# Re-timing the steps that share the scan phase's `prep_ps` bank, and thinning the waits between them

A Trainium2 kernel in raw Bass, reviewed for correctness before it was run.

## The reference

~~~python
import numpy as np
import jax
import jax.numpy as jnp
def _softmax(x, axis=-1):
    return jax.nn.softmax(x, axis=axis)
def _gelu(x):
    return jax.nn.gelu(x, approximate=True)
def _silu(x):
    return jax.nn.silu(x)
def _sigmoid(x):
    return jax.nn.sigmoid(x)
def _layernorm(x, axis=-1, eps=1e-05):
    m = jnp.mean(x, axis=axis, keepdims=True)
    v = jnp.var(x, axis=axis, keepdims=True)
    return (x - m) / jnp.sqrt(v + eps)
def _scatter_add(tgt, idx, src, axis=0):
    return tgt.at[idx].add(src)
def _segment_sum(src, seg, n):
    return jax.ops.segment_sum(src, seg, n)
kernel_name = 'mk_conv_seq_d2_conv_nchw192_r2_9e36c9'
def setup_inputs(seed: int=0):
    np.random.seed(seed)
    _w = jnp.asarray
    def _rec_inputs():
        import jax
        import jax.numpy as jnp
        _gk = jax.random.key(seed)
        x = -0.0002221 + 1 * jax.random.normal(jax.random.fold_in(_gk, 1), (8, 96, 64, 64), jnp.float32)
        return x
    x = _rec_inputs()
    def _L0_conv_setup():
        import jax, jax.numpy as jnp
        import numpy as np
        B, C, H, W = (8, 96, 64, 64)
        K = 17
        PAD = K // 2
        HID = max(C // 4, 32)
        BN_EPS = 1e-05
        def _bn(x, g, b, m, v):
            scale = (g / jnp.sqrt(v + BN_EPS))[None, :, None, None]
            shift = (b - m * g / jnp.sqrt(v + BN_EPS))[None, :, None, None]
            return x * scale + shift
        key = jax.random.key(seed)
        ks = jax.random.split(key, 12)
        x = jax.random.normal(ks[0], (B, C, H, W), dtype=jnp.float32)
        plk_filter = jax.random.normal(ks[1], (C, 1, K, K), dtype=jnp.float32) * 0.05
        bn1_gamma = jnp.ones((C,), jnp.float32)
        bn1_beta = jnp.zeros((C,), jnp.float32)
        bn1_mean = jax.random.normal(ks[2], (C,), dtype=jnp.float32) * 0.1
        bn1_var = jax.random.uniform(ks[3], (C,), jnp.float32, 0.5, 1.5)
        pw_weight = jax.random.normal(ks[4], (C, C), dtype=jnp.float32) * 0.05
        bn2_gamma = jnp.ones((C,), jnp.float32)
        bn2_beta = jnp.zeros((C,), jnp.float32)
        bn2_mean = jax.random.normal(ks[5], (C,), dtype=jnp.float32) * 0.1
        bn2_var = jax.random.uniform(ks[6], (C,), jnp.float32, 0.5, 1.5)
        se_w1 = jax.random.normal(ks[7], (HID, C), dtype=jnp.float32) * 0.05
        se_b1 = jnp.zeros((HID,), jnp.float32)
        se_w2 = jax.random.normal(ks[8], (C, HID), dtype=jnp.float32) * 0.05
        se_b2 = jnp.zeros((C,), jnp.float32)
        gamma = jnp.ones((1,), jnp.float32) * 0.1
        return {'x': x, 'plk_filter': plk_filter, 'bn1_gamma': bn1_gamma, 'bn1_beta': bn1_beta, 'bn1_mean': bn1_mean, 'bn1_var': bn1_var, 'pw_weight': pw_weight, 'bn2_gamma': bn2_gamma, 'bn2_beta': bn2_beta, 'bn2_mean': bn2_mean, 'bn2_var': bn2_var, 'se_w1': se_w1, 'se_b1': se_b1, 'se_w2': se_w2, 'se_b2': se_b2, 'gamma': gamma}
    _L0_conv_all = _L0_conv_setup()
    _L0_conv_in = {k: v for k, v in _L0_conv_all.items() if k in ('plk_filter', 'bn1_gamma', 'bn1_beta', 'bn1_mean', 'bn1_var', 'pw_weight', 'bn2_gamma', 'bn2_beta', 'bn2_mean', 'bn2_var', 'se_w1', 'se_b1', 'se_w2', 'se_b2', 'gamma')}
    del _L0_conv_all
    def _L1_conv_setup():
        import jax, jax.numpy as jnp
        import numpy as np
        DIM = 96
        D_STATE = 16
        D_CONV = 4
        EXPAND = 2
        D_INNER = EXPAND * DIM
        DT_RANK = DIM // 16
        def _silu(x):
            return x * jax.nn.sigmoid(x)
        def _causal_conv(x, w, b):
            L = x.shape[1]
            xp = jnp.pad(x, ((0, 0), (D_CONV - 1, 0), (0, 0)))
            y = sum((xp[:, k:k + L, :] * w[:, k] for k in range(D_CONV)))
            return y + b
        def _selective_scan(x, dt, Bm, Cm, A, D):
            Bsz, L, di = x.shape
            ds = A.shape[1]
            def step(h, inp):
                x_t, dt_t, B_t, C_t = inp
                dA = jnp.exp(dt_t[:, :, None] * A)
                h = dA * h + dt_t[:, :, None] * B_t[:, None, :] * x_t[:, :, None]
                y = jnp.einsum('bds,bs->bd', h, C_t)
                return (h, y)
            h0 = jnp.zeros((Bsz, di, ds), x.dtype)
            xs = (jnp.swapaxes(x, 0, 1), jnp.swapaxes(dt, 0, 1), jnp.swapaxes(Bm, 0, 1), jnp.swapaxes(Cm, 0, 1))
            _, ys = jax.lax.scan(step, h0, xs)
            return jnp.swapaxes(ys, 0, 1) + x * D
        def _mamba(x_seq, W_in, conv_w, conv_b, W_xproj, W_dt, b_dt, A_log, D, W_out):
            xz = x_seq @ W_in
            x, z = (xz[..., :D_INNER], xz[..., D_INNER:])
            x = _silu(_causal_conv(x, conv_w, conv_b))
            proj = x @ W_xproj
            dt = jax.nn.softplus(proj[..., :DT_RANK] @ W_dt + b_dt)
            Bm = proj[..., DT_RANK:DT_RANK + D_STATE]
            Cm = proj[..., DT_RANK + D_STATE:]
            A = -jnp.exp(A_log)
            y = _selective_scan(x, dt, Bm, Cm, A, D)
            return y * _silu(z) @ W_out
        key = jax.random.key(seed)
        ks = jax.random.split(key, 8)
        B, C, H, W = (4, DIM, 32, 32)
        x = jax.random.normal(ks[0], (B, C, H, W), dtype=jnp.float32)
        s_in = 1.0 / np.sqrt(DIM)
        s_xp = 1.0 / np.sqrt(D_INNER)
        s_dt = 1.0 / np.sqrt(DT_RANK)
        params = {'x': x, 'ln_g': jnp.ones((DIM,), jnp.float32), 'ln_b': jnp.zeros((DIM,), jnp.float32), 'W_in': jax.random.normal(ks[1], (DIM, 2 * D_INNER), jnp.float32) * s_in, 'conv_w': jax.random.normal(ks[2], (D_INNER, D_CONV), jnp.float32) * 0.5, 'conv_b': jnp.zeros((D_INNER,), jnp.float32), 'W_xproj': jax.random.normal(ks[3], (D_INNER, DT_RANK + 2 * D_STATE), jnp.float32) * s_xp, 'W_dt': jax.random.normal(ks[4], (DT_RANK, D_INNER), jnp.float32) * s_dt, 'b_dt': jax.random.normal(ks[5], (D_INNER,), jnp.float32) * 0.5 - 4.0, 'A_log': jnp.log(jnp.broadcast_to(jnp.arange(1, D_STATE + 1, dtype=jnp.float32), (D_INNER, D_STATE))) + 0.0, 'D': jnp.ones((D_INNER,), jnp.float32), 'W_out': jax.random.normal(ks[6], (D_INNER, DIM), jnp.float32) * s_xp}
        return params
    _L1_conv_all = _L1_conv_setup()
    _L1_conv_in = {k: v for k, v in _L1_conv_all.items() if k in ('ln_g', 'ln_b', 'W_in', 'conv_w', 'conv_b', 'W_xproj', 'W_dt', 'b_dt', 'A_log', 'D', 'W_out')}
    del _L1_conv_all
    return {'x': x, 'L0_conv_plk_filter': _L0_conv_in['plk_filter'], 'L0_conv_bn1_gamma': _L0_conv_in['bn1_gamma'], 'L0_conv_bn1_beta': _L0_conv_in['bn1_beta'], 'L0_conv_bn1_mean': _L0_conv_in['bn1_mean'], 'L0_conv_bn1_var': _L0_conv_in['bn1_var'], 'L0_conv_pw_weight': _L0_conv_in['pw_weight'], 'L0_conv_bn2_gamma': _L0_conv_in['bn2_gamma'], 'L0_conv_bn2_beta': _L0_conv_in['bn2_beta'], 'L0_conv_bn2_mean': _L0_conv_in['bn2_mean'], 'L0_conv_bn2_var': _L0_conv_in['bn2_var'], 'L0_conv_se_w1': _L0_conv_in['se_w1'], 'L0_conv_se_b1': _L0_conv_in['se_b1'], 'L0_conv_se_w2': _L0_conv_in['se_w2'], 'L0_conv_se_b2': _L0_conv_in['se_b2'], 'L0_conv_gamma': _L0_conv_in['gamma'], 'L1_conv_ln_g': _L1_conv_in['ln_g'], 'L1_conv_ln_b': _L1_conv_in['ln_b'], 'L1_conv_W_in': _L1_conv_in['W_in'], 'L1_conv_conv_w': _L1_conv_in['conv_w'], 'L1_conv_conv_b': _L1_conv_in['conv_b'], 'L1_conv_W_xproj': _L1_conv_in['W_xproj'], 'L1_conv_W_dt': _L1_conv_in['W_dt'], 'L1_conv_b_dt': _L1_conv_in['b_dt'], 'L1_conv_A_log': _L1_conv_in['A_log'], 'L1_conv_D': _L1_conv_in['D'], 'L1_conv_W_out': _L1_conv_in['W_out']}
def reference(x, L0_conv_plk_filter, L0_conv_bn1_gamma, L0_conv_bn1_beta, L0_conv_bn1_mean, L0_conv_bn1_var, L0_conv_pw_weight, L0_conv_bn2_gamma, L0_conv_bn2_beta, L0_conv_bn2_mean, L0_conv_bn2_var, L0_conv_se_w1, L0_conv_se_b1, L0_conv_se_w2, L0_conv_se_b2, L0_conv_gamma, L1_conv_ln_g, L1_conv_ln_b, L1_conv_W_in, L1_conv_conv_w, L1_conv_conv_b, L1_conv_W_xproj, L1_conv_W_dt, L1_conv_b_dt, L1_conv_A_log, L1_conv_D, L1_conv_W_out):
    import jax
    import jax.numpy as jnp
    def _L0_conv_ref(x, plk_filter, bn1_gamma, bn1_beta, bn1_mean, bn1_var, pw_weight, bn2_gamma, bn2_beta, bn2_mean, bn2_var, se_w1, se_b1, se_w2, se_b2, gamma):
        import jax, jax.numpy as jnp
        import numpy as np
        B, C, H, W = (8, 96, 64, 64)
        K = 17
        PAD = K // 2
        HID = max(C // 4, 32)
        BN_EPS = 1e-05
        def _bn(x, g, b, m, v):
            scale = (g / jnp.sqrt(v + BN_EPS))[None, :, None, None]
            shift = (b - m * g / jnp.sqrt(v + BN_EPS))[None, :, None, None]
            return x * scale + shift
        residual = x
        h = _bn(x, bn1_gamma, bn1_beta, bn1_mean, bn1_var)
        h = jax.lax.conv_general_dilated(h, plk_filter, window_strides=(1, 1), padding=[(PAD, PAD), (PAD, PAD)], dimension_numbers=('NCHW', 'OIHW', 'NCHW'), feature_group_count=C)
        h = jnp.einsum('bchw,dc->bdhw', h, pw_weight)
        h = _bn(h, bn2_gamma, bn2_beta, bn2_mean, bn2_var)
        h = jax.nn.gelu(h, approximate=False)
        p = h.mean(axis=(2, 3))
        a = jax.nn.relu(p @ se_w1.T + se_b1)
        a = jax.nn.sigmoid(a @ se_w2.T + se_b2)
        h = h * a[:, :, None, None]
        return residual + gamma * h
    def _L1_conv_ref(x, ln_g, ln_b, W_in, conv_w, conv_b, W_xproj, W_dt, b_dt, A_log, D, W_out):
        import jax, jax.numpy as jnp
        import numpy as np
        DIM = 96
        D_STATE = 16
        D_CONV = 4
        EXPAND = 2
        D_INNER = EXPAND * DIM
        DT_RANK = DIM // 16
        def _silu(x):
            return x * jax.nn.sigmoid(x)
        def _causal_conv(x, w, b):
            L = x.shape[1]
            xp = jnp.pad(x, ((0, 0), (D_CONV - 1, 0), (0, 0)))
            y = sum((xp[:, k:k + L, :] * w[:, k] for k in range(D_CONV)))
            return y + b
        def _selective_scan(x, dt, Bm, Cm, A, D):
            Bsz, L, di = x.shape
            ds = A.shape[1]
            def step(h, inp):
                x_t, dt_t, B_t, C_t = inp
                dA = jnp.exp(dt_t[:, :, None] * A)
                h = dA * h + dt_t[:, :, None] * B_t[:, None, :] * x_t[:, :, None]
                y = jnp.einsum('bds,bs->bd', h, C_t)
                return (h, y)
            h0 = jnp.zeros((Bsz, di, ds), x.dtype)
            xs = (jnp.swapaxes(x, 0, 1), jnp.swapaxes(dt, 0, 1), jnp.swapaxes(Bm, 0, 1), jnp.swapaxes(Cm, 0, 1))
            _, ys = jax.lax.scan(step, h0, xs)
            return jnp.swapaxes(ys, 0, 1) + x * D
        def _mamba(x_seq, W_in, conv_w, conv_b, W_xproj, W_dt, b_dt, A_log, D, W_out):
            xz = x_seq @ W_in
            x, z = (xz[..., :D_INNER], xz[..., D_INNER:])
            x = _silu(_causal_conv(x, conv_w, conv_b))
            proj = x @ W_xproj
            dt = jax.nn.softplus(proj[..., :DT_RANK] @ W_dt + b_dt)
            Bm = proj[..., DT_RANK:DT_RANK + D_STATE]
            Cm = proj[..., DT_RANK + D_STATE:]
            A = -jnp.exp(A_log)
            y = _selective_scan(x, dt, Bm, Cm, A, D)
            return y * _silu(z) @ W_out
        B, C, H, W = x.shape
        xh = jnp.transpose(x, (0, 2, 3, 1))
        mu = xh.mean(-1, keepdims=True)
        var = xh.var(-1, keepdims=True)
        xn = (xh - mu) * jax.lax.rsqrt(var + 1e-05) * ln_g + ln_b
        x_seq = xn.reshape(B, H * W, C)
        mparams = (W_in, conv_w, conv_b, W_xproj, W_dt, b_dt, A_log, D, W_out)
        out_fwd = _mamba(x_seq, *mparams)
        out_bwd = jnp.flip(_mamba(jnp.flip(x_seq, 1), *mparams), 1)
        out = out_fwd + out_bwd
        return jnp.transpose(out, (0, 2, 1)).reshape(B, C, H, W)
    def _gn(v, G=32, eps=1e-05):
        B_, C_, H_, W_ = v.shape
        g = v.reshape(B_, G, C_ // G, H_, W_)
        m = jnp.mean(g, axis=(2, 3, 4), keepdims=True)
        s = jnp.var(g, axis=(2, 3, 4), keepdims=True)
        return ((g - m) / jnp.sqrt(s + eps)).reshape(v.shape)
    def _ln_c(v, eps=1e-06):
        m = jnp.mean(v, axis=1, keepdims=True)
        s = jnp.var(v, axis=1, keepdims=True)
        return (v - m) / jnp.sqrt(s + eps)
    def _ln_t(v, eps=1e-05):
        m = jnp.mean(v, axis=-1, keepdims=True)
        s = jnp.var(v, axis=-1, keepdims=True)
        return (v - m) / jnp.sqrt(s + eps)
    def _to_tokens(v):
        B_, C_, H_, W_ = v.shape
        return v.reshape(B_, C_, H_ * W_).transpose(0, 2, 1)
    def _from_tokens(t, like):
        B_, C_, H_, W_ = like.shape
        return t.transpose(0, 2, 1).reshape(B_, C_, H_, W_)
    x = _L0_conv_ref(x, L0_conv_plk_filter, L0_conv_bn1_gamma, L0_conv_bn1_beta, L0_conv_bn1_mean, L0_conv_bn1_var, L0_conv_pw_weight, L0_conv_bn2_gamma, L0_conv_bn2_beta, L0_conv_bn2_mean, L0_conv_bn2_var, L0_conv_se_w1, L0_conv_se_b1, L0_conv_se_w2, L0_conv_se_b2, L0_conv_gamma)
    x = _L1_conv_ref(x, L1_conv_ln_g, L1_conv_ln_b, L1_conv_W_in, L1_conv_conv_w, L1_conv_conv_b, L1_conv_W_xproj, L1_conv_W_dt, L1_conv_b_dt, L1_conv_A_log, L1_conv_D, L1_conv_W_out)
    return x
_drawn_inputs = setup_inputs
def setup_inputs(seed=0):
    import zlib
    import numpy as np
    out = dict(_drawn_inputs(seed))
    spreads = {'L0_conv_bn1_gamma': (1.0, 0.6),
     'L0_conv_bn1_beta': (0.0, 0.8),
     'L0_conv_bn2_gamma': (1.0, 0.6),
     'L0_conv_bn2_beta': (0.0, 0.8),
     'L0_conv_se_b1': (0.0, 0.8),
     'L0_conv_se_b2': (0.0, 0.8),
     'L1_conv_ln_g': (1.0, 0.2),
     'L1_conv_ln_b': (0.0, 0.1),
     'L1_conv_conv_b': (0.0, 0.1),
     'L1_conv_D': (1.0, 0.2)}
    factors = {'L0_conv_plk_filter': 3.145,
     'L0_conv_bn1_mean': 8.0,
     'L0_conv_bn1_var': 8.0,
     'L0_conv_pw_weight': 3.112,
     'L0_conv_bn2_mean': 8.0,
     'L0_conv_bn2_var': 8.0,
     'L0_conv_se_w1': 8.0,
     'L0_conv_se_w2': 8.0}
    for name, (base, spread) in spreads.items():
        noise = np.random.default_rng([zlib.crc32(name.encode()), seed]).standard_normal(out[name].shape)
        drawn = base * np.exp(spread * noise) if base else spread * noise
        out[name] = jnp.asarray(drawn.astype(out[name].dtype))
    for name, factor in factors.items():
        out[name] = (out[name] * factor).astype(out[name].dtype)
    return out
~~~

## The kernel before

This version passed the check below.

Parts that the change does not touch are left out, as marked.

~~~python
from contextlib import ExitStack
from functools import partial
import concourse.bass as bass
from concourse import mybir
F32 = mybir.dt.float32
BF16 = mybir.dt.bfloat16
ALU = mybir.AluOpType
ACT = mybir.ActivationFunctionType
AX_X = mybir.AxisListType.X
P = 128
B, C, H, W = 8, 96, 64, 64
L = H * W
BN_EPS = 1e-5
LN_EPS = 1e-5
K = 17
PAD = K // 2
XH = W // 2
SHIFTS = PAD + 1
CB = 4
BATCHES = C // CB
FCOLS = SHIFTS * 2
FROWS = 2 * K
CY, CX = 16, 4
ROWS = CY + 2 * PAD
CELLS = 2 * PAD // CX + 1
CELL = CELLS * CX
NCY = H // CY
NEAR = CELLS // 2
XC = W // CX
XP = XC + 2 * NEAR
YG = 4
NYG = CY // YG
DI = 192
HALF = DI // 2
DS = 16
DR = 6
DCONV = 4
T = 1024
SL = 512
NS = L // SL
CHUNKS = L // T
HALO = DCONV - 1
XN = T + 2 * HALO
GC = P // DS
UNITS = DI // GC
HU = UNITS // 2
QN = 32 // GC
ITERS = B * CHUNKS
EXP_LN = 6
LEAD = 8
POOL_UNITS = (2, 6, 10, 14, 18, 22)
# ... lines 52 to 92 left out
def convolution(nc, d, hs):
    with ExitStack() as ctx:
        def sb(name, shape, dt=F32):
            return ctx.enter_context(nc.sbuf_tensor(name, shape, dt))
        def sem(name):
            return ctx.enter_context(nc.semaphore(name))
# ... lines 99 to 114 left out
        pw = [ctx.enter_context(nc.psum_tensor(f"pw{i}", [P, SL], F32)) for i in range(2)]
        pc = [ctx.enter_context(nc.psum_tensor(f"pc{i}", [P, SL], F32)) for i in range(CB)]
# ... lines 117 to 133 left out
        NCONST = 3 + 3 + 4
        X_DMAS = 2 * 3
# ... lines 136 to 350 left out
def pointwise(nc, d, hs, gate, w):
    with ExitStack() as ctx:
        def sb(name, shape, dt=F32):
            return ctx.enter_context(nc.sbuf_tensor(name, shape, dt))
        def sem(name):
            return ctx.enter_context(nc.semaphore(name))
        HID = 32
        GROUPS = B * XH // 4
        GPB = GROUPS // B
# ... lines 360 to 379 left out
        pt = [ctx.enter_context(nc.psum_tensor(f"pt{i}", [P, SL], F32)) for i in range(2)]
        pp = [ctx.enter_context(nc.psum_tensor(f"pp{i}", [P, SL], F32)) for i in range(2)]
        ps = [ctx.enter_context(nc.psum_tensor(f"ps{i}", [P, SL], F32)) for i in range(2)]
# ... lines 383 to 506 left out
def normalise(nc, d, gate, w):
    RING = 8
    NX = 4
    with ExitStack() as ctx:
        def sb(name, shape, dt=F32):
            return ctx.enter_context(nc.sbuf_tensor(name, shape, dt))
        def sem(name):
            return ctx.enter_context(nc.semaphore(name))
# ... lines 515 to 527 left out
        px = [ctx.enter_context(nc.psum_tensor(f"px{i}", [P, SL], F32)) for i in range(NX)]
        pv = [ctx.enter_context(nc.psum_tensor(f"pv{i}", [P, SL], F32)) for i in range(NX)]
# ... lines 530 to 618 left out
def scan(nc, d, w, gate_all):
    with ExitStack() as ctx:
        def sb(name, shape, dt=F32):
            return ctx.enter_context(nc.sbuf_tensor(name, shape, dt))
        def sem(name):
            return ctx.enter_context(nc.semaphore(name))
        def pair(name, make=None):
            return [(make or sem)(f"{name}{i}") for i in range(2)]
        DRIVE_LAG, SCAN_LAG, C_LAG = 1, 2, 3
        BY_POOL = POOL_UNITS
        POOL_QUADS = tuple(sorted({n % 8 // 2 for n in BY_POOL}))
        POOL_LEAD = 2
        NDA, NSLOT, NHR, NHC = 4, 3, 4, 6
        NBLK = SL // P
# ... lines 633 to 665 left out
        u_ps = [ctx.enter_context(nc.psum_tensor(f"u_ps{i}", [P, 2 * SL], F32)) for i in range(NSLOT)]
        y_ps = ctx.enter_context(nc.psum_tensor("y_ps", [P, SL], F32))
        prep_ps = ctx.enter_context(nc.psum_tensor("prep_ps", [P, SL], F32))
# ... lines 669 to 681 left out
        prep_done = sem("prep_done")
        prep_out = sem("prep_out")
        silu_done = sem("silu_done")
        soft_step = sem("soft_step")
# ... lines 686 to 701 left out
        y_sum = sem("y_sum")
        gated = sem("gated")
        projected = sem("projected")
        res_ready = sem("res_ready")
# ... lines 706 to 708 left out
        centred = sem("centred_first")
        tokens_out = sem("tokens_out")
        norm_step = sem("norm_step")
        tokens_scaled = sem("tokens_scaled")
        turned_back = sem("turned_back_first")
        norm_out = sem("norm_out")
        norm_stored = sem("norm_stored_first")
        CARRY_AT = 10
        SKIP_AT = 3
        NPREP = 10
        PART = (slice(0, SL), slice(SL, T), slice(T, T + SL))
        HALVES = (slice(0, T), slice(T, T + SL))
        SILU_AT = 0
        LOW_AT = 1
        DT_AT = (3, 4, 5)
        CONV_AT = ((13, 14, 14), (15, 16, 16), (17, 18, 18))
        SUM_AT = (7, 8, 9)
        U_AT = (10, 12)
        BSPLIT_AT = 5
        XN_AT = 0
        FIRST_LOAD_AT = 13
        BC_AT, B_RAW_AT, B_SPLIT_STORE_AT, STACK_AT = 4, 5, 7, 8
        B_AT = (11, 13)
        C_AT = (14, 16, 18, 20)
        DT_STORE_AT = (10, 12)
        U_STORE_AT = (12, 14)
        TAP_ROWS = tap_rows()
        NG = UNITS // 8
        SLICE_AT, Z_AT = 15, (21, 22)
        SUM_Y_AT, PROJECT_AT, RES_AT, OUT_STORE_AT = (0, 2), 10, 11, 12
        NORM_IN_AT, NORM_GATE_AT, CENTRE_AT, TOKENS_AT, SQUARE_AT, SCALE_AT = 5, 10, (11, 12), 13, 14, 15
        TURN_AT, NORM_OUT_AT, NORM_STORE_AT = 20, 21, 22
        NORM_PASSES = 2 * (ITERS - CHUNKS)
        CHANNELS = (slice(0, SL), slice(SL, SL + SL // 2))
        SLICE_DMAS = 7
        Y_STORE_AT = tuple(8 * (g + 1) + 1 if g < NG - 1 else UNITS for g in range(NG))
        NPD = len(BY_POOL)
        NDD = UNITS - NPD
        def by_dve(n):
            return sum(1 for m in range(n) if m not in BY_POOL)
        def by_pool(n):
            return n - by_dve(n)
        def drives(n, pn):
            return NDD * pn + by_dve(n + 1)
        def pool_drives(n, pn):
            return NPD * pn + by_pool(n + 1)
        def group(n):
# ... lines 756 to 759 left out
        def earlier(lag, u, n, it, dr):
            if isinstance(u, int) and u < lag:
                return None
            if n >= lag:
# ... lines 764 to 769 left out
        OUT_LAG = 2 * CHUNKS
        def slice_of(it):
            return it // CHUNKS - 1, (it + 1) % CHUNKS * T
        def norm_slice(it, dr):
            return it // CHUNKS + 1, it * 3 % CHUNKS * T + dr * SL
        def run(eng, *tasks):
            def ahead(kind, pn):
                for m in range(UNITS):
                    for has, what in tasks:
                        if has == kind:
                            what(m, pn, 0, pn, (False, False))
            ahead("conv", 0)
            ahead("prep", 0)
            for n in range(LEAD):
                for kind, what in tasks:
                    if kind == "front":
                        what(n, n, 0, 0)
            ahead("conv", 1)
            def iteration(it, gates, slices, norms):
                for dr in range(2):
                    p = 2 * it + dr
                    for m in range(UNITS):
                        n = m + LEAD
                        where = (n, it, dr) if n < UNITS else (n - UNITS, it + dr, 1 - dr)
                        for kind, what in tasks:
                            if kind == "front":
                                what(UNITS * p + n, *where)
                            elif kind == "back":
# ... lines 798 to 818 left out
        with nc.Block() as block:
            @block.sync
            def _(sp):
# ... lines 822 to 837 left out
                def load_u(u, n, it, dr):
# ... lines 839 to 850 left out
                    sp.dma_start(u_rep[r][:, :, :].rearrange("p b t -> p (b t)"), rows_by_four(d["u_scr"][dr], n // 8)).then_inc(u_in[r], 16)
                def front(u, n, it, dr):
                    if isinstance(u, int) and u == 0:
                        sp.wait_ge(u_in[0], 16)
                    if n % 8 == 3:
                        load_dt(*later(5, u, n, it, dr))
                    if n % 8 == 5:
                        load_u(*later(3, u, n, it, dr))
                def conv(m, pn, it, dr, beside):
                    if m == XN_AT:
                        counts = (16 * (pn - 1) if beside[1] else 16 * (NORM_PASSES + 1), NPREP * (pn - 1) + 3)
# ... lines 862 to 865 left out
                        for tap, lo, hi, j, at in TAP_ROWS:
                            first = tokens(it, dr) + (tap if dr == 0 else 2 * HALO - tap)
                            sp.dma_start(xn[at:at + hi - lo, j, :], d["xn_scr"][it // CHUNKS, lo:hi, bass.ds(first, T)]).then_inc(xn_in, 16)
                def prep(m, pn, it, dr, beside):
                    first = isinstance(pn, int) and pn == 0
                    bc = d["bc_scr"][dr]
# ... lines 872 to 874 left out
                    if m == BC_AT:
                        out, = ready(NPREP * pn + 4)
                        sp.wait_ge(prep_out, out)
                        for s in range(2):
                            sp.dma_start(bc[:, s * SL:(s + 1) * SL], low[64 * s + 32:64 * s + 64, :]).then_inc(bc_stored, 16)
# ... lines 880 to 904 left out
                    for h in range(2):
                        if m == DT_STORE_AT[h]:
                            made, free = ready(NPREP * pn + 9 + h, UNITS * (pn - 1))
                            sp.wait_ge(prep_out, made)
                            wait(sp, decay_ready, free, not first)
                            for j in range(4):
# ... lines 911 to 916 left out
                        if m == U_STORE_AT[h]:
# ... lines 918 to 921 left out
                            for j in range(4):
# ... lines 923 to 925 left out
                                else:
                                    steps = slice(j // 2 * SL, j // 2 * SL + SL)
                                    sp.dma_start(d["u_scr"][dr][2, :, j % 2, steps], soft[rows, T:]).then_inc(u_stored[h], 16)
                def back(m, p, it, dr):
                    if m in Y_STORE_AT:
                        g = Y_STORE_AT.index(m)
                        made, = ready(NG * p + g + 1)
                        sp.wait_ge(y_ready, made)
                        for b in range(2):
                            for i in range(2):
                                at = 32 * (2 * b + i)
                                row = 32 * (2 * g + b)
                                sp.dma_start(d["y_scr"][dr][it // CHUNKS, row:row + 32, bass.ds(tokens(it, dr) + i * SL, SL)],
                                             y_sb[at:at + 32, :]).then_inc(y_stored, 16)
                def gate(m, k, it, dr, norming):
                    if m == SLICE_AT:
                        image, at = slice_of(it)
# ... lines 943 to 949 left out
                        for to, scr in ((y_fwd, d["y_scr"][0]), (y_bwd, d["y_scr"][1])):
                            sp.dma_start(to[:, 0:SL], scr[image, 0:P, bass.ds(at, SL)]).then_inc(slice_in, 16)
                            for s in range(2):
                                sp.dma_start(to[64 * s:64 * s + 64, SL:], scr[image, P:DI, bass.ds(at + s * (SL // 2), SL // 2)]).then_inc(slice_in, 16)
                def slice_out(m, k, it, dr, norming):
                    if m == OUT_STORE_AT:
                        image, at = slice_of(it)
                        made, = ready(k + 1)
                        sp.wait_ge(res_ready, made)
                        sp.dma_start(d["out"][image, :, bass.ds(at + dr * SL, SL)], res[:, :]).then_inc(out_stored, 16)
                def norm(m, p, it, dr, slicing):
                    if m == NORM_IN_AT:
                        image, at = norm_slice(it, dr)
# ... lines 963 to 973 left out
                LAST = 2 * ITERS
                sp.wait_ge(norm_in, 48 * NORM_PASSES)
                sp.wait_ge(norm_stored, 16 * (NORM_PASSES + 1))
                sp.wait_ge(y_stored, 16 * 4 * NG * LAST)
                sp.wait_ge(slice_in, 16 * SLICE_DMAS * (LAST - OUT_LAG + 1))
                sp.wait_ge(out_stored, 16 * (LAST - OUT_LAG))
                sp.wait_ge(xn_in, 96 * (LAST + 2))
                sp.wait_ge(b_raw_in, 16 * (LAST + 1))
# ... lines 982 to 995 left out
            def _(pe):
                def front(u, n, it, dr):
                    if (was := earlier(DRIVE_LAG, u, n, it, dr)) is None:
                        return
# ... lines 1000 to 1009 left out
                    mm.then_inc(b_spread, 1)
                def back(m, p, it, dr):
                    if m == UNITS:
                        return
# ... lines 1014 to 1026 left out
                    if m % 8 == SKIP_AT:
                        for b in range(2):
                            for i in range(2):
                                at = 32 * (2 * b + i)
                                if g < 2:
                                    rows, cols, steps = slice(0, P), slice(64 * g + 32 * b, 64 * g + 32 * b + 32), PART[i]
                                else:
                                    rows, cols, steps = slice(64 * i, 64 * i + 64), slice(P + 32 * b, P + 32 * b + 32), PART[2]
                                nc.tensor.matmul(y_ps[at:at + 32, :], w["skip"][rows, cols], xa[dr][rows, steps], start=False, stop=False)
                def conv(m, pn, it, dr, beside):
                    for g, j in ((g, j) for g in range(3) for j in range(3) if CONV_AT[g][j] == m):
                        if j == 0:
                            if g == 0:
                                pe.wait_ge(xn_in, 96 * (pn + 1))
                            wait(pe, prep_out, NPREP * pn + g, not isinstance(pn, int) or pn + g > 0)
                            if g == 0 and beside[1]:
                                pe.wait_ge(tokens_out, pn - 1)
                            elif g == 0 and beside[0]:
                                pe.wait_ge(res_ready, pn - 1 - OUT_LAG)
                        if g < 2:
                            mm = nc.tensor.matmul(prep_ps[:, :], w["conv"][:, j, 0:P], xn[:, j, PART[g]], start=(j == 0), stop=(j == 2))
                        else:
                            for s in range(2):
                                mm = nc.tensor.matmul(prep_ps[64 * s:64 * s + 64, :], w["conv"][:, j, P:DI], xn[:, j, PART[s]],
                                                      start=(j == 0), stop=(j == 2))
                        if j == 2:
                            mm.then_inc(prep_done, 1)
                def prep(m, pn, it, dr, beside):
                    if m == LOW_AT:
                        pe.wait_ge(silu_done, pn + 1)
                        pe.wait_ge(prep_out, NPREP * pn + 3)
                        if beside[0]:
                            pe.wait_ge(gated, 2 * (pn - 1 - OUT_LAG) + 1)
                        for s in range(2):
                            nc.tensor.matmul(prep_ps[64 * s:64 * s + 64, :], w["low"][:, 0, :], xa[dr][:, PART[s]], start=True, stop=False)
                        for s in range(2):
                            rows = slice(64 * s, 64 * s + 64)
                            mm = nc.tensor.matmul(prep_ps[rows, :], w["low"][rows, 1, :], xa[dr][rows, PART[2]], start=False, stop=True)
                        mm.then_inc(prep_done, 1)
                    if m in DT_AT:
                        g = DT_AT.index(m)
                        pe.wait_ge(prep_out, NPREP * pn + 4 + g)
                        if g == 0 and beside[0]:
                            pe.wait_ge(gated, 2 * (pn - 1 - OUT_LAG) + 2)
                        if g < 2:
                            rows = slice(64 * g, 64 * g + DR)
                            mm = nc.tensor.matmul(prep_ps[:, :], w["dt"][rows, 0:P], low[rows, :], start=True, stop=True)
                        else:
                            for s in range(2):
                                rows = slice(64 * s, 64 * s + DR)
                                mm = nc.tensor.matmul(prep_ps[64 * s:64 * s + 64, :], w["dt"][rows, P:DI], low[rows, :], start=True, stop=True)
                        mm.then_inc(prep_done, 1)
                    if m in SUM_AT:
                        g = SUM_AT.index(m)
                        pe.wait_ge(prep_out, NPREP * pn + 7 + g)
                        pe.wait_ge(soft_step, 2 * (2 * pn + g // 2) + 2)
                        nc.tensor.matmul(prep_ps[:, :], w["ident"][:, :], soft[:, PART[g]], start=True, stop=False)
                        nc.tensor.matmul(prep_ps[:, :], w["ident"][:, :], dt_sb[:, PART[g]], start=False, stop=True).then_inc(prep_done, 1)
                def gate(m, k, it, dr, norming):
                    if m == Z_AT[0]:
                        pe.wait_ge(slice_in, 16 * SLICE_DMAS * (k + 1))
                        if norming:
                            pe.wait_ge(norm_out, k + OUT_LAG)
                        else:
                            pe.wait_ge(prep_out, NPREP * (k + OUT_LAG + 1) + 3)
                        nc.tensor.matmul(prep_ps[:, :], w["z"][:, 0:P], xz[:, :], start=True, stop=True).then_inc(z_made, 1)
                    if m == Z_AT[1]:
                        pe.wait_ge(z_out, 2 * k + 1)
                        for s in range(2):
                            mm = nc.tensor.matmul(prep_ps[64 * s:64 * s + 64, 0:SL // 2], w["z"][:, P:DI], xz[:, s * (SL // 2):(s + 1) * (SL // 2)],
                                                  start=True, stop=True)
                        mm.then_inc(z_made, 1)
                def slice_out(m, k, it, dr, norming):
                    for h in range(2):
                        if m == SUM_Y_AT[h]:
                            if h == 0:
                                pe.wait_ge(slice_in, 16 * SLICE_DMAS * (k + 1))
                                pe.wait_ge(z_out, 2 * (k + 1))
                            else:
                                pe.wait_ge(prep_out, NPREP * (k + OUT_LAG + 1) + 4)
                            to = prep_ps[:, 0:SL // (h + 1)]
                            nc.tensor.matmul(to, w["ident"][:, :], y_fwd[:, CHANNELS[h]], start=True, stop=False)
                            nc.tensor.matmul(to, w["ident"][:, :], y_bwd[:, CHANNELS[h]], start=False, stop=True).then_inc(y_sum, 1)
                    if m == PROJECT_AT:
                        pe.wait_ge(gated, 2 * k + 2)
                        pe.wait_ge(prep_out, NPREP * (k + OUT_LAG + 2))
                        for s in range(2):
                            cols = slice(s * (SL // 2), (s + 1) * (SL // 2))
                            nc.tensor.matmul(prep_ps[0:C, cols], w["out"][:, 0, :], y_bwd[:, cols], start=True, stop=False)
                            mm = nc.tensor.matmul(prep_ps[0:C, cols], w["out"][:, 1 + s, :], y_bwd[:, SL:], start=False, stop=True)
                        mm.then_inc(projected, 1)
                def norm(m, p, it, dr, slicing):
                    if m == CENTRE_AT[0]:
                        pe.wait_ge(norm_in, 48 * (p + 1))
                        pe.wait_ge(centrer_gated, p + 1)
                        if slicing:
                            pe.wait_ge(res_ready, p - OUT_LAG + 1)
                        else:
                            pe.wait_ge(prep_out, NPREP * (p + 2))
                    for j in range(NBLK):
                        if m == CENTRE_AT[j // 2]:
                            to, tok = prep_ps[:, j * C:(j + 1) * C], slice(j * P, (j + 1) * P)
                            nc.tensor.matmul(to, nh[:, tok], gated_centrer[:, :], start=True, stop=False)
                            mm = nc.tensor.matmul(to, nx[:, tok], w["centrer"][:, :], start=False, stop=True)
                            if j == NBLK - 1:
                                mm.then_inc(centred, 1)
                    if m == TURN_AT:
                        pe.wait_ge(tokens_scaled, p + 1)
                        pe.wait_ge(prep_out, NPREP * (p + 2) + 3)
                        for j in range(NBLK):
                            mm = nc.tensor.matmul(prep_ps[0:C, j * P:(j + 1) * P], ntok[:, j, :], w["ident"][:, :], start=True, stop=True)
                        mm.then_inc(turned_back, 1)
                run(pe, ("front", front), ("back", back), ("prep", prep), ("slice", slice_out), ("norm", norm), ("conv", conv), ("gate", gate))
            @block.scalar
            def _(act):
                def front(u, n, it, dr):
                    g, q, b = group(n)
                    by_pool_here = n in BY_POOL
                    places = NSLOT if by_pool_here else NDA
                    wait(act, scanned, u - places + 1, not isinstance(u, int) or u >= places)
                    if n == CARRY_AT:
                        act.wait_ge(kept, u - CARRY_AT)
                    r, loads = place(n, dr)
                    if n % 8 == 0:
# ... lines 1151 to 1158 left out
                    if (was := earlier(NDA, u, n, it, dr)) is not None:
# ... lines 1160 to 1164 left out
                        nc.scalar.copy(ends[:, drv, nv:nv + 1], hring[nv % NHR][:, end:end + 1]).then_inc(kept, 1)
                def conv(m, pn, it, dr, beside):
                    for g in range(3):
                        if m == CONV_AT[g][-1] + 1:
                            wait(act, silu_done, pn, pn)
                            act.wait_ge(prep_done, NPREP * pn + g + 1)
                            nc.scalar.activation(xc[:, PART[g]], prep_ps[:, :], ACT.Identity,
                                                 bias=w["conv_b"][:, g // 2:g // 2 + 1]).then_inc(prep_out, 1)
                def prep(m, pn, it, dr, beside):
                    if m == SILU_AT:
                        wait(act, y_ready, NG * (pn - 1), pn)
                        wait(act, u_ready, 2 * (pn - 1), pn)
                        act.wait_ge(prep_out, NPREP * pn + 3)
                        nc.scalar.activation(xa[dr][:, :], xc[:, :], ACT.Silu).then_inc(silu_done, 1)
                        if beside[0]:
                            act.wait_ge(z_out, 2 * (pn - OUT_LAG))
                            nc.scalar.activation(z_sb[:, :], z_sb[:, :], ACT.Silu).then_inc(z_silu, 1)
                        load_exp_ln(nc)
                    if m == LOW_AT + 1:
                        act.wait_ge(prep_done, NPREP * pn + 4)
                        wait(act, bc_stored, 32 * pn, pn)
                        nc.scalar.copy(low[:, :], prep_ps[:, :]).then_inc(prep_out, 1)
                    if m - 1 in DT_AT:
                        g = DT_AT.index(m - 1)
                        h = g // 2
                        if g != 1:
                            wait(act, u_ready, 2 * (pn - 1) + h + 1, pn)
                            wait(act, dt_stored[h], 64 * pn, pn)
                            wait(act, u_stored[h], 64 * pn, pn)
                        act.wait_ge(prep_done, NPREP * pn + 5 + g)
                        nc.scalar.activation(soft[:, PART[g]], prep_ps[:, :], ACT.Abs, bias=w["dt_b"][:, h:h + 1])
                        nc.scalar.activation(dt_sb[:, PART[g]], prep_ps[:, :], ACT.Relu, bias=w["dt_b"][:, h:h + 1]).then_inc(prep_out, 1)
                        if g >= 1:
                            act.wait_ge(prep_out, NPREP * pn + 5 + g)
                            nc.scalar.activation(soft[:, HALVES[h]], soft[:, HALVES[h]], ACT.Exp, scale=-1.0).then_inc(soft_step, 1)
                            act.wait_ge(soft_step, 2 * (2 * pn + h) + 1)
                            nc.scalar.activation(soft[:, HALVES[h]], soft[:, HALVES[h]], ACT.Ln, bias=1.0).then_inc(soft_step, 1)
                    if m - 1 in SUM_AT:
                        g = SUM_AT.index(m - 1)
                        act.wait_ge(prep_done, NPREP * pn + 8 + g)
                        nc.scalar.copy(dt_sb[:, PART[g]], prep_ps[:, :]).then_inc(prep_out, 1)
                def back(n, p, it, dr):
                    if n == 0 or n % 8:
                        return
                    g = n // 8 - 1
                    act.wait_ge(summed, NHC + UNITS * p + n)
                    act.wait_ge(y_stored, 64 * (NG * p + g))
                    nc.scalar.copy(y_sb[:, :], y_ps[:, :]).then_inc(y_ready, 1)
                def gate(m, k, it, dr, norming):
                    if m == Z_AT[0] + 1:
                        wait(act, gated, 2 * k, k)
                        act.wait_ge(z_made, 2 * k + 1)
                        nc.scalar.copy(z_sb[:, 0:SL], prep_ps[:, :]).then_inc(z_out, 1)
                    if m == Z_AT[1] + 1:
                        act.wait_ge(z_made, 2 * k + 2)
                        nc.scalar.copy(z_sb[:, SL:], prep_ps[:, 0:SL // 2]).then_inc(z_out, 1)
                def slice_out(m, k, it, dr, norming):
                    if m == RES_AT:
                        act.wait_ge(projected, k + 1)
                        wait(act, out_stored, 16 * k, k)
                        nc.scalar.copy(res[:, :], prep_ps[0:C, :]).then_inc(res_ready, 1)
                def norm(m, p, it, dr, slicing):
                    if m == NORM_GATE_AT:
                        act.wait_ge(norm_in, 48 * (p + 1))
                        act.wait_ge(centred, p + 1)
                        nc.scalar.activation(gated_centrer[:, :], w["centrer"][:, :], ACT.Copy, scale=gate_now[:, 0:1]).then_inc(centrer_gated, 1)
                    if m == TOKENS_AT:
                        act.wait_ge(turned_back, p + 1)
                        act.wait_ge(centred, p + 2)
                        nc.scalar.copy(ntok[:, :, :], prep_ps[:, 0:NBLK * C].rearrange("p (j c) -> p j c", j=NBLK)).then_inc(tokens_out, 1)
                    if m == SQUARE_AT:
                        act.wait_ge(tokens_out, p + 1)
                        for j in range(NBLK):
                            mm = nc.scalar.activation(squares[:, j, :], ntok[:, j, :], ACT.Square, accum_out=nstat[:, 0, j:j + 1])
                        mm.then_inc(norm_step, 1)
                    if m == SCALE_AT:
                        act.wait_ge(norm_step, 3 * p + 1)
                        nc.scalar.activation(nstat[:, 1, :], nstat[:, 0, :], ACT.Ln, bias=neps[:, 0:1], scale=1.0 / C).then_inc(norm_step, 1)
                        act.wait_ge(norm_step, 3 * p + 2)
                        nc.scalar.activation(nstat[:, 2, :], nstat[:, 1, :], ACT.Exp, scale=-0.5).then_inc(norm_step, 1)
                        act.wait_ge(norm_step, 3 * p + 3)
                        for j in range(NBLK):
                            mm = nc.scalar.activation(ntok[:, j, :], ntok[:, j, :], ACT.Copy, scale=nstat[:, 2, j:j + 1])
                        mm.then_inc(tokens_scaled, 1)
                    if m == NORM_OUT_AT:
                        act.wait_ge(turned_back, p + 2)
                        act.wait_ge(norm_stored, 16 * (p + 1))
                        nc.scalar.activation(nout[:, :], prep_ps[0:C, :], ACT.Identity, bias=w["lng"][:, 1:2], scale=w["lng"][:, 0:1]).then_inc(norm_out, 1)
                act.wait_ge(zeroed, 1)
                load_exp_ln(nc)
                run(act, ("back", back), ("prep", prep), ("slice", slice_out), ("norm", norm), ("conv", conv), ("gate", gate), ("front", front))
            @block.vector
            def _(dve):
                nc.vector.memset(ends[:, 0:2, :], 0.0).then_inc(carried, 1)
                nc.vector.memset(carry[:, :, :], 0.0).then_inc(summed, NHC)
                nc.vector.memset(ends[:, 2, :], 0.0).then_inc(zeroed, 1)
                nc.vector.memset(neps[:, :], LN_EPS).then_inc(centred, 1)
                nc.vector.memset(ntok[:, 0, 0:1], 0.0).then_inc(turned_back, 1)
                nc.vector.memset(nout[:, 0:1], 0.0).then_inc(norm_stored, 16)
                dve.wait_ge(zeroed, 1)
                def drive(v, nv, itv, drv):
                    if nv in BY_POOL:
                        return
                    g, q, b = group(nv)
                    slot = u_ps[nv % NSLOT]
                    r, loads = place(nv, drv)
# ... lines 1271 to 1274 left out
                def scan_unit(v, nv, itv, drv):
# ... lines 1276 to 1288 left out
                    nc.vector.tensor_tensor_scan(hring[nv % NHR][:, ::step], factor[:, ::step], term[:, ::step],
                                                 carry[:, drv, nv:nv + 1], ALU.mult, ALU.add).then_inc(scanned, 1)
                def front(u, n, it, dr):
                    if (was := earlier(DRIVE_LAG, u, n, it, dr)) is not None:
                        drive(*was)
                    if (was := earlier(SCAN_LAG, u, n, it, dr)) is not None:
                        scan_unit(*was)
                def slice_out(m, k, it, dr, norming):
                    for h in range(2):
                        if m == SUM_Y_AT[h]:
                            dve.wait_ge(y_sum, 2 * k + h + 1)
                            if h == 0:
                                dve.wait_ge(z_silu, k + 1)
                            nc.vector.tensor_tensor(y_bwd[:, CHANNELS[h]], prep_ps[:, 0:SL // (h + 1)], z_sb[:, CHANNELS[h]], ALU.mult).then_inc(gated, 1)
                run(dve, ("front", front), ("slice", slice_out))
            @block.gpsimd
            def _(pool):
                def drive(v, nv, itv, drv):
# ... lines 1307 to 1315 left out
                    nc.gpsimd.tensor_tensor(drive_p[k % 2][:, :], u_rep[r][:, b, :], b_rep[q][:, :], ALU.mult).then_inc(pool_drive, 1)
                def front(u, n, it, dr):
                    drive(*later(POOL_LEAD, u, n, it, dr))
                    if (was := earlier(C_LAG, u, n, it, dr)) is None:
# ... lines 1320 to 1326 left out
                    nc.gpsimd.tensor_tensor(hc[nv % NHC][:, :], hring[nv % NHR][:, :], c_rep[q][:, :],
                                            ALU.mult).then_inc(c_applied, 1)
                def prep(m, pn, it, dr, beside):
                    for h in range(2):
                        if m == U_AT[h]:
                            pool.wait_ge(prep_out, NPREP * pn + 9 + h)
                            pool.wait_ge(silu_done, pn + 1)
                            nc.gpsimd.tensor_tensor(soft[:, HALVES[h]], dt_sb[:, HALVES[h]], xa[dr][:, HALVES[h]], ALU.mult).then_inc(u_ready, 1)
# ... lines 1335 to 1340 left out
def output(nc, d):
    with ExitStack() as ctx:
        def sb(name, shape, dt=F32):
            return ctx.enter_context(nc.sbuf_tensor("last_" + name, shape, dt))
        def sem(name):
            return ctx.enter_context(nc.semaphore("last_" + name))
        R = 4
        NO = 4
# ... lines 1349 to 1357 left out
        pz = [ctx.enter_context(nc.psum_tensor(f"pz{i}", [P, 2 * SL], F32)) for i in range(2)]
        po = [ctx.enter_context(nc.psum_tensor(f"po{i}", [P, SL], F32)) for i in range(NO)]
# ... lines 1360 to 1368 left out
        with nc.Block() as block:
# ... lines 1370 to 1393 left out
            def _(pe):
# ... lines 1395 to 1402 left out
                def project(s):
                    pe.wait_ge(gated, s + 1)
                    after(pe, res_ready, s - NO + 1)
                    for h in range(2):
# ... lines 1407 to 1410 left out
            def _(act):
                def gate(s):
                    act.wait_ge(z_made, s + 1)
                    after(act, gated, s - R + 1)
# ... lines 1415 to 1424 left out
            def _(dve):
                def multiply(s):
# ... lines 1427 to 1429 left out
                    after(dve, projected, s - R + 1)
                    nc.vector.tensor_tensor(yg[:, r, :, :], ys[:, r, :, :], sz[:, r, :, :], ALU.mult).then_inc(gated, 1)
                over_last(dve, (0, multiply))
def mixer_weights(nc, ctx):
# ... lines 1434 to 1438 left out
    return {n: ctx.enter_context(nc.sbuf_tensor("w_" + n, s, t)) for n, (s, t) in shapes.items()}
def vision_mixer_kernel(nc, d):
    d["act_scr"] = nc.dram_tensor("act_scr", [B, C, L], F32, kind="Internal").ap()
    d["xn_scr"] = nc.dram_tensor("xn_scr", [B, C, L + 2 * HALO], F32, kind="Internal").ap()
    d["y_scr"] = [nc.dram_tensor(f"y_scr{i}", [B, DI, L], F32, kind="Internal").ap() for i in range(2)]
    d["dt_scr"] = [nc.dram_tensor(f"dt_scr{i}", [DI // 64, 32, 2, T], F32, kind="Internal").ap() for i in range(2)]
    d["u_scr"] = [nc.dram_tensor(f"u_scr{i}", [DI // 64, 32, 2, T], F32, kind="Internal").ap() for i in range(2)]
    d["split_scr"] = [nc.dram_tensor(f"split_scr{i}", [3, P, P], F32, kind="Internal").ap() for i in range(2)]
    d["bc_scr"] = [nc.dram_tensor(f"bc_scr{i}", [2 * DS, T], F32, kind="Internal").ap() for i in range(2)]
    with ExitStack() as ctx:
        w = mixer_weights(nc, ctx)
        with nc.sbuf_tensor("gate", [C, B], F32) as gate:
            with nc.sbuf_tensor("hs", [P, C * B * XH], F32) as hs:
# ... lines 1452 to 1510 left out
def kernel(**inputs):
# ... lines 1512 to 1516 left out
    for name, a in layout({k: np.asarray(v) for k, v in inputs.items()}).items():
        arrays["in_" + name] = a
        drams[name] = nc.dram_tensor("in_" + name, a.shape, mybir.dt.from_np(a.dtype), kind="ExternalInput").ap()
    drams["out"] = nc.dram_tensor("out", (B, C, L), F32, kind="ExternalOutput").ap()
# ... lines 1521 to 1524 left out
~~~

## The change

The scan phase passes convolution, projection, gating, output and normalisation results through one PSUM bank, `prep_ps`, at fixed unit slots of each 24-unit pass. The change respaces those slots: the second channel-half sum moves from slot 2 to slot 10, and project, centre, conv, turn and z move later. The second z copy moves to the start of the next pass on ScalarE, ahead of the SiLU. Waits on TensorE that the new order is meant to make redundant are dropped, so TensorE stalls less on the shared bank.

~~~diff
--- before.py
+++ after.py
@@ -720,9 +720,9 @@
         HALVES = (slice(0, T), slice(T, T + SL))
         SILU_AT = 0
         LOW_AT = 1
         DT_AT = (3, 4, 5)
-        CONV_AT = ((13, 14, 14), (15, 16, 16), (17, 18, 18))
+        CONV_AT = ((15, 16, 16), (17, 18, 18), (19, 20, 20))
         SUM_AT = (7, 8, 9)
         U_AT = (10, 12)
         BSPLIT_AT = 5
         XN_AT = 0
@@ -733,12 +733,12 @@
         DT_STORE_AT = (10, 12)
         U_STORE_AT = (12, 14)
         TAP_ROWS = tap_rows()
         NG = UNITS // 8
-        SLICE_AT, Z_AT = 15, (21, 22)
-        SUM_Y_AT, PROJECT_AT, RES_AT, OUT_STORE_AT = (0, 2), 10, 11, 12
-        NORM_IN_AT, NORM_GATE_AT, CENTRE_AT, TOKENS_AT, SQUARE_AT, SCALE_AT = 5, 10, (11, 12), 13, 14, 15
-        TURN_AT, NORM_OUT_AT, NORM_STORE_AT = 20, 21, 22
+        SLICE_AT, Z_AT = 15, (22, 23)
+        SUM_Y_AT, PROJECT_AT, RES_AT, OUT_STORE_AT = (0, 10), 12, 13, 14
+        NORM_IN_AT, NORM_GATE_AT, CENTRE_AT, TOKENS_AT, SQUARE_AT, SCALE_AT = 5, 10, (13, 14), 15, 16, 17
+        TURN_AT, NORM_OUT_AT, NORM_STORE_AT = 21, 22, 23
         NORM_PASSES = 2 * (ITERS - CHUNKS)
         CHANNELS = (slice(0, SL), slice(SL, SL + SL // 2))
         SLICE_DMAS = 7
         Y_STORE_AT = tuple(8 * (g + 1) + 1 if g < NG - 1 else UNITS for g in range(NG))
@@ -1065,10 +1065,8 @@
                         mm.then_inc(prep_done, 1)
                     if m in DT_AT:
                         g = DT_AT.index(m)
                         pe.wait_ge(prep_out, NPREP * pn + 4 + g)
-                        if g == 0 and beside[0]:
-                            pe.wait_ge(gated, 2 * (pn - 1 - OUT_LAG) + 2)
                         if g < 2:
                             rows = slice(64 * g, 64 * g + DR)
                             mm = nc.tensor.matmul(prep_ps[:, :], w["dt"][rows, 0:P], low[rows, :], start=True, stop=True)
                         else:
@@ -1102,15 +1100,14 @@
                             if h == 0:
                                 pe.wait_ge(slice_in, 16 * SLICE_DMAS * (k + 1))
                                 pe.wait_ge(z_out, 2 * (k + 1))
                             else:
-                                pe.wait_ge(prep_out, NPREP * (k + OUT_LAG + 1) + 4)
+                                pe.wait_ge(prep_out, NPREP * (k + OUT_LAG + 2))
                             to = prep_ps[:, 0:SL // (h + 1)]
                             nc.tensor.matmul(to, w["ident"][:, :], y_fwd[:, CHANNELS[h]], start=True, stop=False)
                             nc.tensor.matmul(to, w["ident"][:, :], y_bwd[:, CHANNELS[h]], start=False, stop=True).then_inc(y_sum, 1)
                     if m == PROJECT_AT:
                         pe.wait_ge(gated, 2 * k + 2)
-                        pe.wait_ge(prep_out, NPREP * (k + OUT_LAG + 2))
                         for s in range(2):
                             cols = slice(s * (SL // 2), (s + 1) * (SL // 2))
                             nc.tensor.matmul(prep_ps[0:C, cols], w["out"][:, 0, :], y_bwd[:, cols], start=True, stop=False)
                             mm = nc.tensor.matmul(prep_ps[0:C, cols], w["out"][:, 1 + s, :], y_bwd[:, SL:], start=False, stop=True)
@@ -1131,9 +1128,8 @@
                             if j == NBLK - 1:
                                 mm.then_inc(centred, 1)
                     if m == TURN_AT:
                         pe.wait_ge(tokens_scaled, p + 1)
-                        pe.wait_ge(prep_out, NPREP * (p + 2) + 3)
                         for j in range(NBLK):
                             mm = nc.tensor.matmul(prep_ps[0:C, j * P:(j + 1) * P], ntok[:, j, :], w["ident"][:, :], start=True, stop=True)
                         mm.then_inc(turned_back, 1)
                 run(pe, ("front", front), ("back", back), ("prep", prep), ("slice", slice_out), ("norm", norm), ("conv", conv), ("gate", gate))
@@ -1214,12 +1210,12 @@
                     if m == Z_AT[0] + 1:
                         wait(act, gated, 2 * k, k)
                         act.wait_ge(z_made, 2 * k + 1)
                         nc.scalar.copy(z_sb[:, 0:SL], prep_ps[:, :]).then_inc(z_out, 1)
-                    if m == Z_AT[1] + 1:
+                def slice_out(m, k, it, dr, norming):
+                    if m == 0:
                         act.wait_ge(z_made, 2 * k + 2)
                         nc.scalar.copy(z_sb[:, SL:], prep_ps[:, 0:SL // 2]).then_inc(z_out, 1)
-                def slice_out(m, k, it, dr, norming):
                     if m == RES_AT:
                         act.wait_ge(projected, k + 1)
                         wait(act, out_stored, 16 * k, k)
                         nc.scalar.copy(res[:, :], prep_ps[0:C, :]).then_inc(res_ready, 1)
@@ -1251,9 +1247,9 @@
                         act.wait_ge(norm_stored, 16 * (p + 1))
                         nc.scalar.activation(nout[:, :], prep_ps[0:C, :], ACT.Identity, bias=w["lng"][:, 1:2], scale=w["lng"][:, 0:1]).then_inc(norm_out, 1)
                 act.wait_ge(zeroed, 1)
                 load_exp_ln(nc)
-                run(act, ("back", back), ("prep", prep), ("slice", slice_out), ("norm", norm), ("conv", conv), ("gate", gate), ("front", front))
+                run(act, ("back", back), ("slice", slice_out), ("prep", prep), ("norm", norm), ("conv", conv), ("gate", gate), ("front", front))
             @block.vector
             def _(dve):
                 nc.vector.memset(ends[:, 0:2, :], 0.0).then_inc(carried, 1)
                 nc.vector.memset(carry[:, :, :], 0.0).then_inc(summed, NHC)
~~~

## The check

The check is the build for the chip, then a run in the instruction-level simulator with its race detector on. The run must end, and the outputs must be finite and agree with the reference within bounds. The ways it can end:

A. it passes
B. a data race: two accesses to the same memory (SBUF, PSUM or DRAM) that nothing orders, a PSUM bank conflict among them
C. a semaphore race: a wait that different increments can meet, or an increment or clear that is not ordered with a wait and can change what the wait sees
D. deadlock or hang: instructions wait on each other for ever, whether the build finds the cycle, the simulator stops, or the run times out
E. NaN or inf turns up in an output or on the way
F. wrong values: finite, but they differ from the reference by more than the check allows
G. a read of memory that was never written or still holds another tile's data, or an access out of bounds
H. the build refuses the kernel: no space, an operand or instruction that the hardware rules do not allow, or a check of the builder such as low-precision accumulation
I. the chip stops the program with an error

## The review, before the run

The main risk is `prep_ps`, one 2 KiB bank that TensorE overwrites with `start=True` and ScalarE or VectorE drains. Each new write needs an edge from the previous drain. UNITS is 24. In pass p, `prep` works for pn = p+1, `conv` for pn = p+2, and `slice_out` for k = p − OUT_LAG. The occupants are taken in their new order.

**Sum 0, low, dt.** `slice_out` at m = 0 waits `z_out >= 2*(k+1)`. ScalarE now provides this in its own m = 0 slice step, and `("slice", slice_out)` moved ahead of `prep`, so the SiLU's wait on `z_out` is already met. LOW waits `gated` 2k+1. DT waits `prep_out` +4, the LOW drain. The dropped `gated` wait at DT is safe, because sum 1 no longer sits between LOW and DT.

**Sum 1 at m = 10.** It waits `prep_out >= NPREP*(k+OUT_LAG+2)`, the last SUM drain (ScalarE m = 10). VectorE blocks at m = 10 after its front work. Nothing TensorE or ScalarE needs to get there comes from later VectorE work, so there is no cycle.

**Project at m = 12.** It waits `gated` 2k+2. The dropped `prep_out` wait is implied by sum 1 in TensorE order. Safe.

**Centre at 13/14.** It waits `res_ready` or `prep_out` NPREP*(p+2). Safe.

**Conv at 15–20.** Group 0 waits `tokens_out >= pn-1`, that is p+1, or `res_ready`. Group g waits `prep_out >= NPREP*pn+g`. Safe between groups.

**Turn at m = 21.** This is the place that deserves the least trust. `CONV_AT[2]` is (19, 20, 20), and ScalarE drains group 2 at `m == CONV_AT[g][-1] + 1`, which is 21. TURN on TensorE is also at m = 21 and overwrites `prep_ps[0:C, ...]` across all 512 columns. Its only remaining wait is `tokens_scaled >= p+1`.

- ScalarE raises `tokens_scaled` at m = 17, inside `norm`, which precedes even the group 0 drain of that unit.
- For p = 0, pn = 2: conv group 2 began after `prep_out >= 22`. The group 2 drain raises it to 23. The deleted line waited for exactly 23 (`NPREP * (p + 2) + 3`).
- After that, TensorE's own order only places TURN after the group 2 matmuls. It says nothing about ScalarE's read of their result.

An indirect edge is the remaining hope.
- TensorE's front at m = 21 handles unit 24p+28. Its body is partly hidden, but reusing one of three `u_ps` slots should need unit 24p+25 scanned. That needs ScalarE's front at m = 17.
- Back at m = 21 needs unit 24p+21 applied, whose decay ScalarE made at m = 13.
- The `y_ready` count for its group comes from ScalarE m = 16.

Nothing found reaches ScalarE's m = 21. The read `nc.scalar.activation(xc[:, PART[g]], prep_ps[:, :], ...)` and the TURN matmuls are therefore unordered on the same bank and quadrants 0–2. The Trainium skill's PSUM page says the chip does not arbitrate such pairs and raises a collision error. Normalisation runs from the first pass, so this appears long before the gate and slice steps begin.

**Z at 22/23.** With `norming` it waits `norm_out`, and ScalarE's NORM_OUT (m = 22) follows its conv drain. Without it, it waits `prep_out` +3. Z's second half waits `z_out` 2k+1. The final pass leaves one second half undrained, but the visible code has no later consumer of it, so it looks harmless.

**Other buffers.**
- `y_bwd` is multiplied at m = 10, projected at 12 and reloaded at 15.
- `z_sb`'s second half is written at m = 0, before the SiLU that reads it.
- `res` is guarded by `out_stored`.
- `nout` is guarded by `norm_stored`.

Shapes, dtypes and numerics do not change. The counts still match, and no wait was added that could close a cycle.

If the overlap really happened, `xc` would also take turned tokens, but the detector should report the missing edge first.

Chances: A 4%, B 90%, C 1%, D 2%, E 0.5%, F 1.5%, G 0.5%, H 0.25%, I 0.25%.

Forecast: B

## The result

The version failed with a data race.

~~~text
PsumBankConflict: PSUM bank conflict (core 0): Activation READ(prep_ps) and the earlier PE WRITE(prep_ps) both use PSUM bank 7, partitions 0-31, and nothing orders them: the earlier instruction is PE instruction #2274 and engine Activation is only synchronized with PE instructions through #2264. Two engines may not access one 2048-byte PSUM bank within the same 32-partition quadrant at the same time, reads included and whether or not their bytes overlap (here partitions 0-95 on PE and 0-127 on Activation): the bank is one single-ported RAM per partition and the hardware does not arbitrate. On trn2 the NEFF runs to completion and NRT reports TRAINIUM_NC_ERROR_TYPE_PSUM_COLLISION (NRT_EXEC_COMPLETED_WITH_ERR, code 1004), a colliding read can return corrupted data and a colliding Activation or DVE write is mostly dropped; measured for every pairing of a PE write, an Activation read or write and a DVE read or write in one block, clean across quadrants and across banks. Order the two with a semaphore wait, or put them on different banks. (neuron-cc's scheduler fences such pairs, in a pass concourse does not run; Tile serializes the accesses to each PSUM bank.)
Prior Instruction I-5223 :  PE Matmult out=[dt.float32@prep_ps_set+384:[[512, 96], [1, 128]]] in=[dt.float32@w_ident_set:[[128, 128], [1, 128]], dt.float32@ntok_set+288:[[384, 128], [1, 96]]] start_tensor_calc=True stop_tensor_calc=True tile_size=(128, 128) tile_position=(0, 0)  update:S[turned_back_first]++1
Current Instruction I-7562 : ACT Activation wait:S[prep_done]>=R[Activation_tmp_7559] out=[dt.float32@xc_set+1024:[[1536, 128], [1, 512]]] in=[dt.float32@prep_ps_set:[[512, 128], [1, 512]], dt.float32@w_conv_b_set+1:[[2, 128], [1, 1]], 1, 0] func=ActivationFunctionType.Identity  update:S[prep_out]++1
~~~

## The repair

A later version passed the same check. Against the failing version:

~~~diff
--- before.py
+++ after.py
@@ -1123,18 +1123,19 @@
                     for j in range(NBLK):
                         if m == CENTRE_AT[j // 2]:
                             to, tok = prep_ps[:, j * C:(j + 1) * C], slice(j * P, (j + 1) * P)
                             nc.tensor.matmul(to, nh[:, tok], gated_centrer[:, :], start=True, stop=False)
                             mm = nc.tensor.matmul(to, nx[:, tok], w["centrer"][:, :], start=False, stop=True)
                             if j == NBLK - 1:
                                 mm.then_inc(centred, 1)
                     if m == TURN_AT:
                         pe.wait_ge(tokens_scaled, p + 1)
+                        pe.wait_ge(prep_out, NPREP * (p + 2) + 3)
                         for j in range(NBLK):
                             mm = nc.tensor.matmul(prep_ps[0:C, j * P:(j + 1) * P], ntok[:, j, :], w["ident"][:, :], start=True, stop=True)
                         mm.then_inc(turned_back, 1)
                 run(pe, ("front", front), ("back", back), ("prep", prep), ("slice", slice_out), ("norm", norm), ("conv", conv), ("gate", gate))
             @block.scalar
             def _(act):
                 def front(u, n, it, dr):
                     g, q, b = group(n)
                     by_pool_here = n in BY_POOL
~~~

## Why

The fault is a write to a shared bank that may start before its previous content has been read. `prep_ps` carries conv group 2 and then the turned-back tokens, and the change deleted the only wait that placed the read of the first before the write of the second.

**The two instructions.** The report identifies both by their operands.
- The PE write goes to `prep_ps_set+384`, reads `ntok_set+288` and updates `turned_back_first`. With P = 128 and C = 96, that is j = 3, the last of the four TURN matmuls.
- The ScalarE read writes `xc_set+1024` with bias `w_conv_b_set+1`. That is `PART[2]` and column `g // 2 = 1`, so it is the drain of conv group 2.

**The slots after the change.**
- `CONV_AT[2]` is (19, 20, 20), so TensorE closes group 2 at m = 20. That closing matmul raises `prep_done`.
- ScalarE drains the group when `m == CONV_AT[g][-1] + 1`, which is m = 21.
- `TURN_AT` is also 21. A slot number fixes order only within one engine's stream, so it places the turn after the conv matmuls and nothing more.

**What TURN still waited for.** Only `pe.wait_ge(tokens_scaled, p + 1)` was left. ScalarE raises `tokens_scaled` in its `SCALE_AT` step at m = 17, four slots before the group 2 drain. TensorE can therefore finish group 2, find `tokens_scaled` already met, and overwrite `prep_ps[0:C, ...]` while the conv result is still unread.

The drain itself waits on `prep_done`, which orders it after the conv matmuls but not against the turn. This agrees with the message: Activation is synchronised with PE through #2264, while the conflicting write is #2274. The conflict is reported for partitions 0-31. The two footprints share partitions 0-95.

**The repair.** One line is added at TURN: `pe.wait_ge(prep_out, NPREP * (p + 2) + 3)`. `prep_out` rises ten times per pass number: three conv drains, one low, three dt and three sum, all on ScalarE. The `prep` work of pn = p+1 ends at 10(p+2). The conv drains of pn = p+2 then make it 10(p+2)+1, +2 and +3. The awaited value is thus the completion of exactly the read in the report, so the line cures the race rather than hiding it.

It closes no cycle: the repaired version ran to its end. The drain's `prep_done` wait is met by TensorE's m = 20 work, and ScalarE waits for the turn at `NORM_OUT_AT`, m = 22, after the drain.

**What did not have to be undone.** The repaired version keeps every other part of the change: the new slots, sum 1 at 10, the z copy moved into `slice_out`, the new task order on ScalarE, and the other two dropped waits (`gated` at DT, `prep_out` at PROJECT). It passed, so none of these fails the check while the wait at TURN is in place.

**Not settled.** The drain's threshold is held in a register and the loop code is partly left out, and the message does not name the trip on which the report fired. Whether the two accesses would overlap in time on hardware was not run, nor was the old slot table without this wait.

## On a chip

Yes, it could do harm: the Trainium skill's PSUM page says that two engines on one bank and quadrant are not arbitrated, that the run ends with status 1004 and that colliding reads mostly return wrong data. Even without a simultaneous access, the code shows that a turn running ahead of the drain would put turned tokens into `xc` as the convolution result. No run on a chip is shown.

## The review in hindsight

The review forecast B and named the exact pair. The deciding step set the drain slot against the turn slot: ScalarE drains group 2 at `CONV_AT[g][-1] + 1`, which is 21, and TURN is also 21 with only `tokens_scaled` left, raised at m = 17. It then matched the deleted threshold, 23 for pn = 2, to that same drain, and looked for an indirect edge through the front and back work before calling the pair unordered. Its clearing of the dropped waits at DT and PROJECT agrees with the repair, which leaves both out.

## What to carry to other kernels

When steps that share one PSUM bank are moved to new slots and a wait is dropped as redundant, name the drain that the wait stood for and check that the next writer still waits, directly or through other waits, on an increment that cannot come before that drain has completed. Slot order in one engine's stream says nothing about another engine's read of the same bank. A wait on the new step's input, here `tokens_scaled`, does not by itself show that the bank's previous content has been taken out. Check each dropped wait separately: of the three deleted here without a replacement, only one had to come back.
